# A change to a kernel

A Trainium2 kernel in raw Bass. Each change is traced through the code before it is run; then its result is given, and at the end why.

## The inputs

The reference program's inputs, by name, type and shape:

~~~text
L0_attn_hidden_states: float32 [1, 1024, 256]
L0_attn_Wq: float32 [256, 256]
L0_attn_Wk: float32 [256, 64]
L0_attn_Wv: float32 [256, 64]
L0_attn_Wo: float32 [256, 256]
L0_ffn_gate_w: float32 [60, 256]
L0_ffn_shared_gate_w: float32 [1, 256]
L0_ffn_w13: float32 [60, 352, 256]
L0_ffn_w2: float32 [60, 256, 176]
L0_ffn_se_gate_up_w: float32 [1408, 256]
L0_ffn_se_down_w: float32 [256, 704]
L0_c: float32 [1, 256]
L0_wmod: float32 [256, 1536]
~~~

## The kernel

This version passes the check below. Parts that the changes do not touch are left out, as marked.

~~~python
import concourse.bass as bass
# ... lines 2 to 8 stand in the diff
    P = 128
    NT, NC = S // P, D // P
    HD, NH, NG = 16, 16, 4
    HP = 32
    AR = 4 * HD
    BM = 2 * HD
    BR = BM + 2
    NP = NH // 2
    QKV = (NH + 2 * NG) * HD
    NE, TOPK = 60, 4
    I13 = w13_in.shape[2] // NC
    I = I13 // 2
# ... lines 21 to 26 left out
    MAXOV = (S * TOPK) // P - 1
    EPS = 1e-5
    RING = 10
    LAPS = NE // RING
    BUFS = 5
# ... lines 32 to 34 left out
    Q_FILL, O_FILL = [4 * LEAD + 1], []
    fills = 4 * LEAD + 1
    for n in range(STEPS):
# ... lines 38 to 41 left out
            O_FILL.append(fills)
        if n % NT == NT - 2 and n < STEPS - 2:
# ... lines 44 to 55 stand in the diff
            return ctx.enter_context(nc.sbuf_tensor(name, shape, dt))
        def ps(name, shape):
            return ctx.enter_context(nc.psum_tensor(name, shape, f32))
# ... lines 59 to 65 stand in the diff
        QT = sb("QT", [P, NP, S], bf16)
        QSB = sb("QSB", [P, NT, NH, AR], bf16)
        QTB = sb("QTB", [P, 2, 2, 512], bf16)
        KT = sb("KT", [P, NG, S], bf16)
        negm = sb("negm", [P, 2, 4, 4])
        SC = sb("SC", [P, 2048])
        VA = sb("VA", [P, NT, NG, HP])
        QSA = QS[:, 0:NT * NH * AR].rearrange("p (t h c) -> p t h c", t=NT, h=NH)
        QSf = QS[:, :].bitcast(f32)
# ... lines 75 to 97 left out
        mhalf = sb("mhalf", [P, NT])
        minus1 = sb("minus1", [P, 16])
# ... lines 100 to 117 stand in the diff
        KSB = hT[:, :, :].rearrange("p c s -> p (c s)").bitcast(bf16).rearrange("p (t g c) -> p t g c", t=NT, g=NG)
# ... lines 119 to 125 stand in the diff
        mask = SC[:, :].bitcast(bf16)[:, 4 * grid:5 * grid].rearrange("p (t e) -> p t e", t=NT)
        gt = SC[:, 3 * grid:3 * grid + NE * (NT - 1)].rearrange("p (e k) -> p e k", e=NE)
        gtmp = small[:, 0:2 * D].rearrange("p (k n) -> p k n", k=2)
        wog = wide[:, 0:NC * D].rearrange("p (c n) -> p c n", c=NC)
        AT = qkv[:, :, :].rearrange("p t n -> p (t n)")[:, 0:NT * D].rearrange("p (t n) -> p t n", t=NT)
        KTB = wide[:, NC * D:NC * D + NG * S // 2].bitcast(bf16).rearrange("p (g s) -> p g s", g=NG)
        QTf = QT[:, :, :].rearrange("p h s -> p (h s)").bitcast(f32)
        QSBf = QSB[:, :, :, :].rearrange("p t h c -> p (t h c)").bitcast(f32)
        SH = QTf[:, 0:NT * D].rearrange("p (t n) -> p t n", t=NT)
# ... lines 135 to 148 stand in the diff
        shh = [wide[:, ISH * (1 + b):ISH * (2 + b)] for b in range(2)]
        shT = wide[:, 3 * ISH:3 * ISH + NSC * P].rearrange("p (c n) -> p c n", c=NSC)
# ... lines 151 to 158 left out
        BANK = [EP[0][:, 0], EP[0][:, 1], EP[1][:, 0], EP[1][:, 1], M2[:, 0], M2[:, 1], PV[:, :], M3[:, :]]
        MR = [BANK[4], BANK[5], BANK[7]]
# ... lines 161 to 168 stand in the diff
        s_qkv, s_qkvev, s_rope, s_split, s_qs, s_qa = (sem(n) for n in ("s_qkv", "s_qkvev", "s_rope", "s_split", "s_qs", "s_qa"))
        s_kb, s_qb, s_neg, s_negh, s_div, s_rsum, s_minus1 = (sem(n) for n in ("s_kb", "s_qb", "s_neg", "s_negh", "s_div", "s_rsum", "s_minus1"))
        s_qk, s_qkd, s_qkA, s_qkD = (sem(n) for n in ("s_qk", "s_qkd", "s_qkA", "s_qkD"))
        m_fill, m_free, a_free, s_negm = sem("m_fill"), sem("m_free"), sem("a_free"), sem("s_negm")
# ... lines 173 to 179 stand in the diff
        o_ld = sem("o_ld")
        s_yg = [sem(f"s_yg{t}") for t in range(NT)]
        s_acc, s_fin, out_st, dv, s_xm, s_base, s_finp, s_weighted, s_raw = sem("s_acc"), sem("s_fin"), sem("out_st"), sem("dv"), sem("s_xm"), sem("s_base"), sem("s_finp"), sem("s_weighted"), sem("s_raw")
# ... lines 183 to 185 left out
        QK = [(0, "K", 0, 0), (0, "Q", 0, 0), (0, "K", 1, 0), (1, "K", 1, 0), (0, "Q", 0, 2), (0, "K", 0, 2),
              (1, "K", 0, 2), (1, "Q", 0, 0), (0, "K", 1, 2), (1, "K", 1, 2), (1, "Q", 0, 2), (0, "Q", 0, 4),
              (1, "Q", 0, 4), (0, "Q", 0, 6), (1, "Q", 0, 6)]
        QK_DVE = (1, "K", 0, 0)
        Q1_M, Q1_COPY = 3, 4
        K_LAST = 1 + max(n for n, item in enumerate(QK) if item[1] == "K")
# ... lines 192 to 199 left out
        def qk_evac(item, bank):
            h, kind, part, j = item
            dst = QT if kind == "Q" else (KT, KTB)[part]
# ... lines 203 to 205 left out
        def _(sp):
# ... lines 207 to 223 left out
            def load_pair(e, k):
                sp.dma_start(w13[:, k:k + 2, :], w13_in[bass.ds(e, 2), :, :].rearrange("e p n -> p e n")).then_inc(ld_w[k // 2], 16)
                sp.dma_start(w2[0:OWN, k // 2, 0, :], w2_in[bass.ds(e * I, OWN), :]).then_inc(ld_w[k // 2], 16)
                sp.dma_start(w2[:, k // 2, 2, :], w2_in[bass.ds(e * I + OWN, 2 * SHARED), :]).then_inc(ld_w[k // 2], 16)
# ... lines 228 to 275 stand in the diff
            for t in range(NT):
                sp.dma_start(YG[t], ychoice[TOPK * P * t:TOPK * P * (t + 1), :].rearrange("(p k) n -> p k n", k=TOPK)).then_inc(s_yg[t], 16)
# ... lines 278 to 286 left out
        def _(pool):
# ... lines 288 to 291 left out
            pool.affine_select(out=ident[:, :], in_=ident[:, :], compare_op=ALU.not_equal, fill=1.0,
                               base=0, pattern=[[-1, P]], channel_multiplier=1).then_inc(s_ident, 1)
# ... lines 294 to 306 left out
            for h in range(2):
                tt = slice(4 * h, 4 * h + 4)
# ... lines 309 to 319 left out
            def parts_of_q_in_B(h):
                tt = slice(4 * h, 4 * h + 4)
# ... lines 322 to 330 left out
            def divide(u):
# ... lines 332 to 338 left out
                pool.tensor_tensor(AT[:, 4 * qh:4 * qh + 4, 4 * HD * g:4 * HD * (g + 1)].rearrange("p t (j d) -> p t j d", j=4),
                                   o[:, :, :, 0:HD], rsum[:, u % 2].unsqueeze(3).to_broadcast([P, 4, 4, HD]), ALU.mult).then_inc(s_div, 1)
# ... lines 341 to 344 left out
            pool.wait_ge(s_split, 2)
            parts_of_q_in_B(0)
# ... lines 347 to 365 stand in the diff
            for h in range(2):
                tt = slice(4 * h, 4 * h + 4)
                pool.wait_ge(s_var2, h + 1)
                pool.tensor_tensor(rstd[:, tt], veps[:, tt], mhalf[:, 0:4], ALU.pow).then_inc(s_rstd, 1)
                pool.wait_ge(s_tr2, 2 * h + 2)
# ... lines 371 to 427 stand in the diff
                    ins = pool.tensor_tensor(x[:, t, :], x[:, t, :], YG[t][:, k, :], ALU.add)
                    if k < TOPK - 1:
                        ins.then_inc(s_acc, 1)
                        pool.wait_ge(s_acc, n * (TOPK - 1) + k + 1)
                ins.then_inc(s_finp, 1)
        @block.scalar
        def _(act):
            act.wait_ge(ld_c, 16)
            nc.scalar.activation(ccol[:, 1, :], ccol[:, 0, :], ACT.Exp, scale=-1.0).then_inc(s_ec, 1)
            def modulated(dst, bank, tp, k):
                for c in range(NC):
                    ins = nc.scalar.activation(dst[:, c, 256 * tp:256 * tp + 256].rearrange("p (t n) -> p t n", t=2),
                                               bank.rearrange("p (t c n) -> p t c n", t=2, c=NC)[:, :, c, :], ACT.Identity,
                                               scale=modc[:, k + 1, c:c + 1], bias=modc[:, k, c:c + 1])
# ... lines 442 to 466 left out
            for n, item in enumerate(QK):
# ... lines 468 to 475 left out
                dst, src = qk_evac(item, BANK[n % 4])
                nc.scalar.activation(dst, src, ACT.Copy).then_inc(s_qkA, 1)
            def take_B(u):
                act.wait_ge(m_fill, Q_FILL[u])
                src = MR[(Q_FILL[u] - 1) % 3].bitcast(bf16).rearrange("p (j s) -> p j s", j=2)
                nc.scalar.activation(QTB[0:AR + BR, u % 2], src[0:AR + BR], ACT.Copy).then_inc(a_free, 1)
            def take_output(u):
                act.wait_ge(m_fill, O_FILL[u])
                nc.scalar.activation(OT[:, :], MR[(O_FILL[u] - 1) % 3], ACT.Copy).then_inc(a_free, 1)
            def take_sums(u):
# ... lines 486 to 488 left out
                nc.scalar.activation(OT[:, :], PV[:, :], ACT.Copy).then_inc(s_atev, 1)
            def attention_T(tp):
                act.wait_ge(s_at, tp + 1)
                for c in range(NC):
                    ins = nc.scalar.activation(hT[:, c, 256 * tp:256 * tp + 256].rearrange("p (t n) -> p t n", t=2),
                                               BANK[AT_BANK[tp]].rearrange("p (t c n) -> p t c n", t=2, c=NC)[:, :, c, :], ACT.Copy)
                ins.then_inc(s_trev, 1)
# ... lines 496 to 507 stand in the diff
                nc.scalar.activation(probs[:, tt, :], probs[:, tt, :], ACT.Exp).then_inc(s_pe, 1)
            take_B(0)
            for n in range(STEPS):
                u, s = divmod(n, NT)
# ... lines 512 to 515 left out
                for p in range(2):
# ... lines 517 to 519 left out
                    nc.scalar.activation(PT[n % 3][:, 2 * p:2 * p + 2, :], EP[p][:, :, :], ACT.Exp, scale=HD ** -0.5).then_inc(e_done, 1)
# ... lines 521 to 526 left out
            rows_T2(0)
            rows_T2(1)
# ... lines 529 to 535 stand in the diff
            rows_T2(3)
            router_exp(1)
            nc.scalar.activation(sgate[:, 0, :], sgate[:, 1, :], ACT.Exp, scale=-1.0).then_inc(s_pe, 1)
            def shared_evac(t):
# ... lines 540 to 544 left out
                nc.scalar.activation(shT[0:SLAST, 5, :], BANK[5][0:SLAST, P:2 * P], ACT.Copy).then_inc(s_shT, 1)
# ... lines 546 to 549 left out
                nc.scalar.activation(shg.rearrange("p (a n) -> p a n", a=2), EP[0][:, :, 0:SHH], ACT.Silu).then_inc(s_silu, 1)
            act.wait_ge(s_raw, 1)
# ... lines 552 to 561 stand in the diff
                if not first:
                    act.wait_ge(m_h, e - 1)
                nc.scalar.activation(SL[b], BANK[b][:, 0:I], ACT.Silu).then_inc(m_silu, 1)
            for k in range(RING):
                silu(k, k % 2, first=k < 2)
            with act.Fori(1, LAPS - 1) as o:
                for k in range(RING):
# ... lines 569 to 575 stand in the diff
                    act.wait_ge(m_gu, i + (NE + 1))
                    act.wait_ge(m_h, i + NE)
                    nc.scalar.activation(SL[0], BANK[0][:, 0:I], ACT.Silu).then_inc(m_silu, 1)
            for t in range(EARLY, NT):
# ... lines 580 to 583 left out
            for t in POOL_TILES:
                act.wait_ge(s_yg[t], 16)
                for k in range(TOPK):
                    nc.scalar.activation(YG[t][:, k, :], YG[t][:, k, :], ACT.Copy, scale=top[:, t, k:k + 1]).then_inc(s_weighted, 1)
        @block.vector
        def _(dve):
            count = [0]
            def then(ins):
                count[0] += 1
                ins.then_inc(dv, 1)
                dve.wait_ge(dv, count[0])
# ... lines 595 to 626 left out
            for h in range(2):
                tt = slice(4 * h, 4 * h + 4)
# ... lines 629 to 663 left out
            dst, src = qk_evac(QK_DVE, BANK[6])
# ... lines 665 to 671 left out
            def row_max(k, heads):
# ... lines 673 to 675 left out
                for j in heads:
                    src = take()
# ... lines 678 to 730 left out
            def shared_mul(t):
                dve.wait_ge(s_silu, t + 1)
                dve.wait_ge(s_up, t + 1)
                if t >= 2:
                    dve.wait_ge(s_shtr, t - 1)
                nc.vector.tensor_tensor(shh[t % 2].rearrange("p (a n) -> p a n", a=2), shg.rearrange("p (a n) -> p a n", a=2),
                                        EP[1][:, :, 0:SHH], ALU.mult).then_inc(s_shh, 1)
            def shared_out(t):
                dve.wait_ge(s_dn, t + 1)
                nc.vector.scalar_tensor_tensor(out=SH[:, t, :], in0=BANK[6 + t % 2][:, 0:D], scalar=sgate[:, 0, t:t + 1],
                                               in1=MOD[:, 5, :], op0=ALU.mult, op1=ALU.mult).then_inc(s_sh, 1)
            lg = BANK[6][:, 0:NT * (NE + 1)].rearrange("p (t e) -> p t e", t=NT)
            sm = small
            mxl, sml = sm[:, 0:NT], sm[:, NT:2 * NT]
            def router(h):
                tt = slice(4 * h, 4 * h + 4)
                wide4 = lambda v: v[:, tt].unsqueeze(2).to_broadcast([P, 4, NE])
                dve.wait_ge(s_lg, h + 1)
                then(nc.vector.reduce_max(mxl[:, tt], lg[:, tt, 0:NE], AX.X))
                nc.vector.tensor_copy(sgate[:, 1, tt], lg[:, tt, NE])
                nc.vector.tensor_tensor(probs[:, tt, :], lg[:, tt, 0:NE], wide4(mxl), ALU.subtract).then_inc(s_ld, 1)
                dve.wait_ge(s_pe, 2 * h + 1)
# ... lines 753 to 759 left out
                then(ins)
                for t in range(4 * h, 4 * h + 4):
                    ins = nc.vector.max_index(topi[:, t, :], top[:, t, :], probs[:, t, :])
# ... lines 763 to 774 stand in the diff
            second_norm(1)
            router(1)
# ... lines 777 to 786 stand in the diff
            dve.wait_ge(s_cnt, 1)
            then(nc.vector.tensor_tensor(gt, cnt.unsqueeze(2).to_broadcast([P, NE, NT - 1]),
                                         thr.unsqueeze(1).to_broadcast([P, NE, NT - 1]), ALU.is_gt))
            then(nc.vector.reduce_sum(nov, gt, AX.X))
            then(nc.vector.tensor_tensor_scan(inc, ones[:, 0:NE], nov, 0.0, ALU.mult, ALU.add))
            then(nc.vector.tensor_tensor(off, inc, nov, ALU.subtract))
            then(nc.vector.tensor_scalar(off, off, float(P), float(P * (NE - 1)), ALU.mult, ALU.add))
            then(nc.vector.tensor_tensor(off, off, base, ALU.subtract))
            nc.vector.scalar_tensor_tensor(out=slot[:, :, :], in0=rank, scalar=float(P), in1=off.unsqueeze(1).to_broadcast([P, NT, NE]),
# ... lines 796 to 819 stand in the diff
                    nc.vector.tensor_copy(HST[b][:, 0:P], BANK[4 + b][:, 0:P])
# ... lines 821 to 824 left out
            def rows_T(e1, b):
                dve.wait_ge(m_xt, e1)
                nc.vector.tensor_copy(XGT[b], BANK[2 + b][:, 0:D]).then_inc(m_xtev, 1)
            def hidden(e1, b, pb):
                dve.wait_ge(m_silu, e1)
                nc.vector.tensor_tensor(HS[pb][:, I * b:I * b + I], SL[b], BANK[b][:, I:2 * I], ALU.mult).then_inc(m_h, 1)
            def result(e, k, sent):
                dve.wait_ge(m_y, e + 1)
                if sent is not None:
                    dve.wait_ge(y_st[k % BUFS], sent)
                nc.vector.tensor_tensor(YS[k % BUFS], BANK[6 + k % 2][:, 0:D], MOD[:, 5, :], ALU.mult).then_inc(m_yev, 1)
# ... lines 836 to 860 left out
                result(e, e, 16 * (e // BUFS))
# ... lines 862 to 868 stand in the diff
                    rows_T(i + (NE + 1), 0)
                    hidden(i + (NE + 1), 0, 0)
                    hidden_T(i + (NE // 2 + 1), 0, both=False)
# ... lines 872 to 885 left out
            dve.wait_ge(s_base, 1)
# ... lines 887 to 895 left out
        def _(pe):
            mm, tr = nc.tensor.matmul, nc.tensor.transpose
# ... lines 898 to 937 left out
            def transpose_qk(item, bank, done):
# ... lines 939 to 944 left out
                for i in range(2):
                    for t in range(4):
                        if kind == "Q":
                            src = QSA[:, 4 * h + t, 2 * (j + i):2 * (j + i) + 2, :].rearrange("p h c -> p (h c)")
                        else:
                            src = (KSA, KSB)[part][:, 4 * h + t, j + i, :]
# ... lines 951 to 973 left out
            def scores_for_max(k, heads):
# ... lines 975 to 977 left out
                for j in heads:
                    rows = slice(AR * (j % 2), AR * (j % 2) + AR)
# ... lines 980 to 999 left out
            def scores(n, p):
                u, tt = divmod(n, NT)
# ... lines 1002 to 1005 left out
                for i in range(2):
                    rows = slice(AR * i, AR * i + AR)
                    mm(EP[p][:, i, :], KT[rows, g, keys], QT[rows, 2 * g + p, queries], start=True, stop=False)
                for i in range(2):
                    rows = slice(AR * i, AR * i + BR)
                    ins = mm(EP[p][:, i, :], KTB[rows, g, keys], QTB[rows, u % 2, p, :], start=False, stop=True)
                ins.then_inc(e_fill, 1)
            def output(n):
                u, tt = divmod(n, NT)
# ... lines 1015 to 1121 left out
            def shared_T(t):
                pe.wait_ge(s_shh, t + 1)
                if t:
                    pe.wait_ge(s_shT, t)
                for c in range(NSC):
                    w = P if c < NSC - 1 else SLAST
                    ins = tr(BANK[4 + c // 4][0:w, (c % 4) * P:(c % 4 + 1) * P], shh[t % 2][:, c * P:c * P + w], I_)
                ins.then_inc(s_shtr, 1)
            def shared_down(t):
                pe.wait_ge(s_shT, t + 1)
                if t >= 2:
                    pe.wait_ge(s_sh, t - 1)
                else:
                    pe.wait_ge((s_cnt, s_slot)[t], 1)
# ... lines 1136 to 1139 left out
            shared_T(0)
            shared_in(1, 1, s_up)
            ranks()
            shared_in(2, 0, s_gate)
# ... lines 1144 to 1154 stand in the diff
                pe.wait_ge(ld, n)
                for c in range(NC):
                    ins = tr(BANK[2 + b][:, c * P:(c + 1) * P], XG[q][:, c * P:(c + 1) * P], I_)
                ins.then_inc(m_xt, 1)
# ... lines 1159 to 1211 left out
            pe.wait_ge(ld_w[0], 64 * LAPS + 48)
# ... lines 1213 to 1215 left out
            pe.wait_ge(m_yev, NE - 2)
            down_own(NE // 2, 1, RING // 2 - 1)
            hidden_T(NE + 1, 0, both=False)
            down_shared(1, RING // 2 - 1)
# ... lines 1220 to 1226 stand in the diff
                    rows(0, 0, o_ld, i * 64)
                    gate_up(i + (NE + 1), 0, 0)
                    hidden_T(i + (NE + 1), 0, both=False)
                    pe.wait_ge(m_yev, i + NE)
                    down_own(i + (NE // 2 + 1), 0, 0, experts=1)
                    down_shared(0, 0, experts=1)
            pe.wait_ge(m_yev, NE)
# ... lines 1234 to 1242 left out
def kernel(**inputs):
# ... lines 1244 to 1247 left out
    S, D = a["attn_hidden_states"].shape[1:]
    P, NC = 128, D // 128
    E, I2, _ = a["ffn_w13"].shape
    I = I2 // 2
# ... lines 1252 to 1254 left out
    table = lambda f: np.ascontiguousarray(f(ang).astype(np.float32).reshape(S // P, P, half // 2).transpose(1, 0, 2))
    arrays = {
# ... lines 1257 to 1265 left out
        "w13": a["ffn_w13"].reshape(E, I2, NC, P).transpose(0, 3, 2, 1).reshape(E, P, NC * I2),
        "w2": a["ffn_w2"].transpose(0, 2, 1).reshape(E * I, D),
    }
    arrays = {k: np.ascontiguousarray(v) for k, v in arrays.items()}
# ... lines 1270 to 1278 stand in the diff
    return np.asarray(r.results[0]["out"]).reshape(1, S, D)
~~~

## The check

Each version is built for the chip and then run in the instruction-level simulator with its race detector on. The run must end, and the outputs must be finite and agree with the reference within bounds. A version can fail by a data race, a semaphore race, a deadlock, NaN or inf, wrong values, a read of memory that it has not written, or a refusal by the build. The simulator fills memory that was never written with NaN and refuses most reads of bytes that still belong to an earlier tile. The race detector takes semaphore waits and drains, with what follows from them, as order. Queue order serves between TensorE's matmuls and transposes, except in the row-tile case below; on another engine it does not order a compute instruction's write after an earlier compute instruction's read, whatever the distance. It also counts as data races, when nothing orders them, two engines on one PSUM bank and 32-partition quadrant, reads included; two matmuls from different row tiles of one tiling mode into one bank and quadrant; and two Pool instructions in which different Q7 cores both read or both write the same 16 partitions, the cores being counted from each operand's start partition. A wait on an engine's compute instruction covers its earlier compute instructions. Most reads of SBUF or PSUM bytes last written under another tensor's name are refused, padding included.

## Change 1, to the kernel above

~~~diff
--- before.py
+++ after.py
@@ -2,7 +2,7 @@
 from concourse import mybir
 from contextlib import ExitStack
 def adaln_layer(nc, x_in, cos_in, sin_in, c_in, wmod_in, wqkv_in, wo_in, wr_in, segu_in, sedn_in,
-                w13_in, w2_in, xdisp, ychoice, out):
+                w13_in, w2_in, h2rows, ychoice, out):
     f32, bf16, i32, u32 = mybir.dt.float32, mybir.dt.bfloat16, mybir.dt.int32, mybir.dt.uint32
     ALU, ACT, AX = mybir.AluOpType, mybir.ActivationFunctionType, mybir.AxisListType
     S, D = x_in.shape
@@ -44,12 +44,10 @@
             fills += 1
             Q_FILL.append(fills)
         fills += half
-    EARLY = NT - 1
+    EARLY = NT - 2
     AT_BANK, WO_BANK, H2_BANK = (4, 5, 5, 7), (7, 4, 4, 5), (5, 7, 7, 4)
-    NB = xdisp.shape[0] // P
+    NB = NE + MAXOV
     POOL_TILES = (2, 5)
-    RW = D + 1
-    N_EMPTY = BUFS + 1
     ctx = ExitStack()
     with ctx:
         def sb(name, shape, dt=f32):
@@ -59,7 +57,7 @@
         def sem(name):
             return ctx.enter_context(nc.semaphore(name))
         x = sb("x", [P, NT, D])
-        xh = sb("xh", [P, NT, RW])
+        xh = sb("xh", [P, NT, D])
         hT = sb("hT", [P, NC, S])
         qkv = sb("qkv", [P, NT, QKV])
         QS = sb("QS", [P, 3 * 4 * 512 * 2], bf16)
@@ -100,18 +98,18 @@
         rstd = sb("rstd", [P, NT])
         mx = sb("mx", [P, 2, 4, 4, 2])
         rsum = sb("rsum", [P, 2, 4, 4])
-        iota_i = sb("iota_i", [P, NE], i32)
-        iotaf = sb("iotaf", [P, NE])
-        place_i = sb("place_i", [P, TOPK, NT], u32)
-        spare_i = sb("spare_i", [P, BUFS], u32)
+        iotaf = sb("iotaf", [P, P])
+        one_up = sb("one_up", [P, 1])
+        apart = sb("apart", [P, NB + BUFS - 1])
         zero = sb("zero", [P, 4], u32)
-        yplace = sb("yplace", [P, BUFS], u32)
+        tab = sb("tab", [P, 2, NB], u32)
         top = sb("top", [P, NT, 8])
         topi = sb("topi", [P, NT, 8], u32)
         topf = sb("topf", [P, NT, 8])
         sgate = sb("sgate", [P, 2, NT])
         slotk = sb("slotk", [P, NT * TOPK])
-        sloti = sb("sloti", [P, NT * TOPK], u32)
+        row = sb("row", [P, NT * TOPK])
+        blk = sb("blk", [P, NT * TOPK])
         novi = sb("novi", [1, 1], i32)
         ovei = sb("ovei", [1, MAXOV + 1], i32)
         KSA = SC[:, :].bitcast(bf16).rearrange("p (t g c) -> p t g c", t=NT, g=NG)
@@ -119,7 +117,6 @@
         crep = OT[:, 0:NC * P].rearrange("p (c n) -> p c n", c=NC)
         rt = xh[:, :, :].rearrange("p t n -> p (t n)")[:, 0:16 * (NH + NG) * 4].rearrange("p (k t n) -> p k t n", k=4, t=4)
         small = wqkv[:, :, :].rearrange("p c n -> p (c n)")
-        empty = SC[:, 0:BUFS * RW].rearrange("p (b n) -> p b n", b=BUFS)
         grid = NT * NE
         probs = SC[:, 0:grid].rearrange("p (t e) -> p t e", t=NT)
         slot = SC[:, grid:2 * grid].rearrange("p (t e) -> p t e", t=NT)
@@ -135,14 +132,16 @@
         OH = QTf[:, 2048:2048 + NT * TOPK * NE].rearrange("p (t k e) -> p t k e", t=NT, k=TOPK)
         PR = QSBf[:, 0:NT * TOPK * NE].rearrange("p (t k e) -> p t k e", t=NT, k=TOPK)
         h2T = QSBf[:, 2048:2048 + NC * S].rearrange("p (c s) -> p c s", c=NC)
-        rows3 = lambda v: v.rearrange("p (t n) -> p t n", t=NT)
-        XC = [xh, rows3(QSf[:, 0:NT * RW]), rows3(QSf[:, NT * RW:2 * NT * RW]),
-              rows3(qkv[:, :, :].rearrange("p t n -> p (t n)")[:, 0:NT * RW])]
+        hTf = hT[:, :, :].rearrange("p c s -> p (c s)")
+        by_row = KT[:, :, :].rearrange("p g s -> p (g s)").rearrange("p (i r) -> p i r", r=P)
+        by_block = hTf.bitcast(bf16)[:, 0:NT * TOPK * NB].rearrange("p (i b) -> p i b", b=NB)
+        values = qkv[:, :, :].rearrange("p t n -> p (t n)").bitcast(bf16)[:, 0:NT * TOPK * 2 * NB].rearrange("p (i v b) -> p i v b", v=2, b=NB)
+        tabf = hTf[:, 1472:1472 + 6 * NB].rearrange("p (k b) -> p k b", b=NB)
         at = [0]
         def carve(rows, width, n):
             at[0] += width * n
             return [QSf[0:rows, at[0] - width * (n - b):at[0] - width * (n - b) + width] for b in range(n)]
-        XG, YS, XGT = carve(P, RW, BUFS), carve(P, D, BUFS), carve(P, D, 2)
+        XG, YS, XGT = carve(P, D, BUFS), carve(P, D, BUFS), carve(P, D, 2)
         SL, HS, HST = carve(P, I, 2), carve(P, 2 * I, 2), carve(P, 3 * P, 2)
         wmod = wide[:, :].rearrange("p (c n) -> p c n", c=NC)
         shg = wide[:, 0:ISH]
@@ -161,8 +160,8 @@
         ld_x, ld_c, ld_rope, ld_mod = [sem("ld_x0"), sem("ld_x1")], sem("ld_c"), sem("ld_rope"), [sem("ld_mod0"), sem("ld_mod1")]
         ld_qkv, ld_wo, ld_wr, ld_sh = sem("ld_qkv"), sem("ld_wo"), sem("ld_wr"), sem("ld_sh")
         ld_w = [sem(f"ld_w{r}") for r in range(RING // 2)]
-        empty_st, empty_ok = sem("empty_st"), sem("empty_ok")
-        s_place, s_placed, s_xc, m_place = sem("s_place"), sem("s_placed"), sem("s_xc"), sem("m_place")
+        s_eq, s_one, s_lo, s_hi, s_cells, s_read, s_tab = (sem(n) for n in ("s_eq", "s_one", "s_lo", "s_hi", "s_cells", "s_read", "s_tab"))
+        h2_st, s_zero, m_next, s_over = sem("h2_st"), sem("s_zero"), sem("m_next"), sem("s_over")
         s_ident, s_const, s_iota, s_pad, s_rstd, s_va, s_ks = (sem(n) for n in ("s_ident", "s_const", "s_iota", "s_pad", "s_rstd", "s_va", "s_ks"))
         s_ec, s_crep, s_mod, s_modev, s_modc, s_mod1 = (sem(n) for n in ("s_ec", "s_crep", "s_mod", "s_modev", "s_modc", "s_mod1"))
         s_var, s_h, s_tr, s_trev = (sem(n) for n in ("s_var", "s_h", "s_tr", "s_trev"))
@@ -173,7 +172,7 @@
         e_fill, e_done, pv_step = sem("e_fill"), sem("e_done"), sem("pv_step")
         s_at, s_atev, s_wog, s_ao, s_x1 = (sem(n) for n in ("s_at", "s_atev", "s_wog", "s_ao", "s_x1"))
         s_var2, s_h2, s_tr2, s_tr2ev = (sem(n) for n in ("s_var2", "s_h2", "s_tr2", "s_tr2ev"))
-        s_lg, s_ld, s_pe, s_mask, s_rank, s_cnt, s_slot, s_disp = (sem(n) for n in ("s_lg", "s_ld", "s_pe", "s_mask", "s_rank", "s_cnt", "s_slot", "s_disp"))
+        s_lg, s_ld, s_pe, s_mask, s_rank, s_cnt, s_slot = (sem(n) for n in ("s_lg", "s_ld", "s_pe", "s_mask", "s_rank", "s_cnt", "s_slot"))
         s_gate, s_up, s_silu, s_shh, s_shtr, s_shT, s_dn, s_sh = (sem(n) for n in ("s_gate", "s_up", "s_silu", "s_shh", "s_shtr", "s_shT", "s_dn", "s_sh"))
         xg_ld, y_st = [sem(f"xg_ld{b}") for b in range(BUFS)], [sem(f"y_st{b}") for b in range(BUFS)]
         m_xt, m_xtev, m_gu, m_silu, m_h, m_ht, m_htev, m_y, m_yev = (sem(f"m_{n}") for n in ("xt", "xtev", "gu", "silu", "h", "ht", "htev", "y", "yev"))
@@ -228,48 +227,33 @@
                 sp.dma_start(w2[0:OWN, k // 2, 1, :], w2_in[bass.ds(e * I + OWN + 2 * SHARED, OWN), :]).then_inc(ld_w[k // 2], 16)
             for k in range(0, RING, 2):
                 load_pair(k, k)
-            sp.wait_ge(empty_ok, 2)
-            full = NB - NB % BUFS
-            for b in range(BUFS):
-                sp.dma_start(xdisp[0:full * P, :].rearrange("(a b p) n -> b p a n", b=BUFS, p=P)[b],
-                             empty[:, b, :].unsqueeze(1).to_broadcast([P, full // BUFS, RW])).then_inc(empty_st, 16)
-            sp.dma_start(xdisp[full * P:, :].rearrange("(b p) n -> p b n", p=P), empty[:, 0:NB - full, :]).then_inc(empty_st, 16)
-            def load_rows(e, b):
-                sp.dma_start(XG[b], xdisp[bass.ds(e * P, P), :]).then_inc(xg_ld[b], 16)
-            def expert(e, k, weights, rows):
-                if weights and k % 2 == 0:
+            for h in range(2):
+                sp.wait_ge(s_xm, 2 * h + 2)
+                sp.dma_start(h2rows[512 * h:512 * h + 512, :].rearrange("(t p) d -> p t d", p=P), xh[:, 4 * h:4 * h + 4, :]).then_inc(h2_st, 16)
+            def expert(e, k):
+                if k % 2 == 0:
                     sp.wait_ge(m_y, e - 2)
                     load_pair(e + 6, (k + 6) % RING)
-                if rows:
-                    sp.wait_ge(m_xt, e + 1)
-                    sp.wait_ge(m_place, e + 1)
-                    load_rows(e + BUFS, k % BUFS)
             def overflow_weights(b, done):
                 x = sp.value_load(ovei[0:1, bass.ds(b, 1)], min_val=0, max_val=NE - 1)
                 sp.dma_start(w13[:, 0, :], w13_in[bass.ds(x, 1), :, :].rearrange("e p n -> p (e n)")).then_inc(done, 16)
                 sp.dma_start(w2[0:OWN, 0, 0, :], w2_in[bass.ds(x * I, OWN), :]).then_inc(done, 16)
                 sp.dma_start(w2[0:SHARED, 0, 2, :], w2_in[bass.ds(x * I + OWN, SHARED), :]).then_inc(done, 16)
-            sp.wait_ge(s_disp, 16 * NT * TOPK)
-            for b in range(BUFS):
-                load_rows(b, b)
-            for k in range(RING):
-                expert(k, k, weights=k >= 4, rows=True)
+            for k in range(4, RING):
+                expert(k, k)
             with sp.Fori(1, LAPS - 1) as o:
                 for k in range(RING):
-                    expert(o * RING + k, k, weights=True, rows=True)
-            sp.wait_ge(s_slot, 3)
-            for e in range(NE - RING, NE + 1 - BUFS):
-                if e == NE - 6:
-                    sp.wait_ge(m_y, NE - RING + 2)
-                    overflow_weights(0, ld_w[0])
-                expert(e, e % RING, weights=e + 7 < NE, rows=True)
+                    expert(o * RING + k, k)
+            sp.wait_ge(s_over, 1)
+            for e in range(NE - RING, NE - 6):
+                expert(e, e % RING)
+            sp.wait_ge(m_y, NE - RING + 2)
+            overflow_weights(0, ld_w[0])
             nov = sp.value_load(novi[0:1, 0:1], min_val=1, max_val=MAXOV)
             with sp.If(nov > 1):
                 with sp.Fori(1, nov) as b:
                     sp.wait_ge(m_yev, b + NE)
-                    sp.wait_ge(m_place, b + NE)
                     overflow_weights(b, o_ld)
-                    sp.dma_start(XG[0], xdisp[bass.ds((b + NE) * P, P), :]).then_inc(o_ld, 16)
             for b in range(1, BUFS):
                 sp.wait_ge(y_st[b], 16 * (NE // BUFS))
             sp.wait_ge(y_st[0], nov * 16 + 16 * (NE // BUFS))
@@ -347,19 +331,23 @@
             pool.wait_ge(s_qs, 3)
             parts_of_q_in_B(1)
             minus_max(0)
-            pool.memset(zero[:, :], 0).then_inc(s_place, 1)
-            pool.iota(place_i[:, :, :], pattern=[[1, TOPK], [TOPK * P, NT]], base=0, channel_multiplier=TOPK).then_inc(s_place, 1)
-            pool.iota(spare_i[:, :], pattern=[[P, BUFS]], base=S * TOPK, channel_multiplier=1).then_inc(s_place, 1)
-            pool.wait_ge(s_qk, K_LAST)
-            pool.wait_ge(s_qkd, 1)
-            pool.memset(empty[:, :, 0:D], 0.0).then_inc(empty_ok, 1)
-            pool.wait_ge(s_place, 3)
-            pool.tensor_copy(empty[:, :, D].bitcast(u32), spare_i[:, :]).then_inc(empty_ok, 1)
+            pool.memset(zero[:, :], 0).then_inc(s_zero, 1)
             pool.affine_select(out=upper[:, :], in_=onesb[:, :], compare_op=ALU.is_gt, fill=0.0,
                                base=0, pattern=[[1, P]], channel_multiplier=-1).then_inc(s_const, 1)
-            pool.iota(iota_i[:, :], pattern=[[1, NE]], base=0, channel_multiplier=0).then_inc(s_iota, 1)
+            numbers = small[:, 5 * P:6 * P].bitcast(i32)
+            pool.wait_ge(s_qkvev, NT)
+            pool.iota(numbers, pattern=[[1, P]], base=0, channel_multiplier=0).then_inc(s_iota, 1)
             pool.wait_ge(s_iota, 1)
-            pool.tensor_copy(iotaf[:, :], iota_i[:, :]).then_inc(s_iota, 1)
+            pool.tensor_copy(iotaf[:, :], numbers).then_inc(s_iota, 1)
+            pool.wait_ge(s_iota, 2)
+            pool.iota(numbers[:, 0:1], pattern=[[0, 1]], base=1, channel_multiplier=1).then_inc(s_iota, 1)
+            pool.wait_ge(s_iota, 3)
+            pool.tensor_copy(one_up[:, :], numbers[:, 0:1]).then_inc(s_iota, 1)
+            pool.wait_ge(s_iota, 4)
+            pool.iota(numbers[:, 0:NB + BUFS - 1].rearrange("p (a b) -> p a b", b=BUFS), pattern=[[0, (NB + BUFS - 1) // BUFS], [P, BUFS]],
+                      base=S * TOPK, channel_multiplier=1).then_inc(s_iota, 1)
+            pool.wait_ge(s_iota, 5)
+            pool.tensor_copy(apart[:, :], numbers[:, 0:NB + BUFS - 1]).then_inc(s_iota, 1)
             for u in range(U - 1):
                 minus_max(u + 1)
                 divide(u)
@@ -371,57 +359,56 @@
                 pool.tensor_tensor(xh[:, tt, 0:D], xh[:, tt, 0:D], MOD[:, 4:5, :].to_broadcast([P, 4, D]), ALU.mult).then_inc(s_xm, 1)
                 pool.wait_ge(s_xm, 2 * h + 1)
                 pool.tensor_tensor(xh[:, tt, 0:D], xh[:, tt, 0:D], MOD[:, 3:4, :].to_broadcast([P, 4, D]), ALU.add).then_inc(s_xm, 1)
-            pool.wait_ge(s_at, NT // 2)
-            for k in range(TOPK):
-                pool.tensor_copy(XC[k][:, :, D].bitcast(u32), place_i[:, k, :]).then_inc(s_placed, 1)
-            pool.wait_ge(empty_st, 16 * N_EMPTY)
-            pool.wait_ge(s_placed, TOPK)
-            pool.wait_ge(s_xc, 2)
-            pool.wait_ge(s_slot, 1)
-            pool.wait_ge(s_xm, 4)
-            for t in range(NT):
-                if t == 2:
-                    pool.wait_ge(s_slot, 2)
-                for k in range(TOPK):
-                    i = t * TOPK + k
-                    pool.indirect_dma_start(out=xdisp, out_offset=bass.IndirectOffsetOnAxis(ap=sloti[:, i:i + 1], axis=0),
-                                            in_=XC[k][:, t, :], in_offset=None).then_inc(s_disp, 16)
-            pool.wait_ge(s_sh, EARLY)
-            pool.tensor_tensor(x[:, 0:EARLY, :], x[:, 0:EARLY, :], SH[:, 0:EARLY, :], ALU.add).then_inc(s_base, 1)
-            def place(e, b, ld, n, sent):
-                pool.wait_ge(ld, n)
-                if sent is not None:
-                    pool.wait_ge(y_st[b], sent)
-                pool.tensor_tensor(yplace[:, b:b + 1], XG[b][:, D:RW].bitcast(u32), zero[:, 0:1], ALU.add).then_inc(m_place, 1)
-            def send(e, b, placed, dummy=1):
-                pool.wait_ge(m_place, placed)
+            for h in range(2):
+                ch = slice(16 * h, 16 * h + 16)
+                pool.wait_ge(s_eq, h + 1)
+                pool.tensor_tensor(values[:, ch, 0, :], by_block[:, ch, :], iotaf[:, ch].unsqueeze(2).to_broadcast([P, 16, NB]), ALU.mult).then_inc(s_hi, 1)
+            def rows_of(e, b, done):
+                pool.indirect_dma_start(out=XG[b], out_offset=None, in_=h2rows,
+                                        in_offset=bass.IndirectOffsetOnAxis(ap=tab[:, 0, e:e + 1], axis=0),
+                                        bounds_check=S - 1, oob_is_err=False).then_inc(done, 16)
+            def send(e, b):
+                pool.indirect_dma_start(out=ychoice, out_offset=bass.IndirectOffsetOnAxis(ap=tab[:, 1, e:e + 1], axis=0),
+                                        in_=YS[b], in_offset=None, bounds_check=S * TOPK - 1, oob_is_err=False).then_inc(y_st[b], 16)
+            BEHIND = 6
+            pool.wait_ge(h2_st, 32)
+            pool.wait_ge(s_tab, 2)
+            for e in range(NE + 1 + BEHIND):
+                if e < BUFS:
+                    rows_of(e, e, xg_ld[e])
+                    continue
+                if e <= NE:
+                    pool.wait_ge(m_xt, e - BUFS + 1)
+                    rows_of(e, e % BUFS, xg_ld[e % BUFS])
+                if e == BUFS:
+                    pool.wait_ge(s_sh, EARLY)
+                    pool.tensor_tensor(x[:, 0:EARLY, :], x[:, 0:EARLY, :], SH[:, 0:EARLY, :], ALU.add).then_inc(s_base, 1)
+                if e == BEHIND + BUFS:
+                    pool.wait_ge(s_tab, 3)
+                if BEHIND + BUFS <= e:
+                    pool.wait_ge(m_yev, e - BEHIND - BUFS + 1)
+                    send(e - BEHIND - BUFS, (e - BEHIND - BUFS) % BUFS)
+            for e in range(NE + 1 - BUFS, NE + 1):
                 pool.wait_ge(m_yev, e + 1)
-                pool.tensor_tensor(zero[:, dummy:dummy + 1], zero[:, 0:1], zero[:, 0:1], ALU.add)
-                pool.indirect_dma_start(out=ychoice, out_offset=bass.IndirectOffsetOnAxis(ap=yplace[:, b:b + 1], axis=0),
-                                        in_=YS[b], in_offset=None).then_inc(y_st[b], 16)
-            AHEAD = 2
-            for e in range(AHEAD):
-                place(e, e, xg_ld[e], 16, None)
-            for e in range(BUFS):
-                lap, b = divmod(e + AHEAD, BUFS)
-                place(e + AHEAD, b, xg_ld[b], 16 * lap + 16, 16 * lap if lap else None)
-                send(e, e, e + AHEAD + 1)
-            with pool.Fori(1, NE // BUFS - 1) as o:
-                for k in range(BUFS):
-                    lap, b = divmod(k + AHEAD, BUFS)
-                    place(o * BUFS + (k + AHEAD), b, xg_ld[b], o * 16 + 16 * (lap + 1), o * 16 + 16 * lap)
-                    send(o * BUFS + k, k, o * BUFS + (k + AHEAD + 1))
-            for e in range(NE - BUFS, NE + 1):
-                if e + AHEAD <= NE:
-                    lap, b = divmod(e + AHEAD, BUFS)
-                    place(e + AHEAD, b, xg_ld[b], 16 * lap + 16, 16 * lap)
-                send(e, e % BUFS, min(e + AHEAD, NE) + 1, 1 + max(e + AHEAD - NE, 0))
-            pool.wait_ge(s_slot, 3)
+                send(e, e % BUFS)
+            pool.wait_ge(s_over, 1)
             nov = pool.value_load(novi[0:1, 0:1], min_val=1, max_val=MAXOV)
             with pool.If(nov > 1):
                 with pool.Fori(1, nov) as i:
-                    place(i + NE, 0, o_ld, i * 64, i * 16 + 16 * (NE // BUFS))
-                    send(i + NE, 0, i + (NE + 1))
+                    n = MAXOV - 1
+                    late, spare = tab[:, :, NE:NB], small[:, 0:2 * n].bitcast(u32).rearrange("p (k b) -> p k b", k=2)
+                    nil = zero[:, 0:1].unsqueeze(2).to_broadcast([P, 2, n])
+                    pool.wait_ge(y_st[0], i * 16 + 16 * (NE // BUFS))
+                    pool.tensor_tensor(spare, late[:, :, 1:n + 1], nil, ALU.add).then_inc(m_next, 1)
+                    pool.wait_ge(m_next, i * 2 - 1)
+                    pool.tensor_tensor(late[:, :, 0:n], spare, nil, ALU.add).then_inc(m_next, 1)
+                    pool.wait_ge(m_next, i * 2)
+                    pool.tensor_tensor(zero[:, 1:2], zero[:, 0:1], zero[:, 0:1], ALU.add)
+                    rows_of(NE, 0, o_ld)
+                    pool.wait_ge(m_yev, i + (NE + 1))
+                    pool.tensor_tensor(zero[:, 2:3], zero[:, 0:1], zero[:, 0:1], ALU.add)
+                    send(NE, 0)
+            pool.wait_ge(s_base, 1)
             for n, t in enumerate(POOL_TILES):
                 pool.wait_ge(s_weighted, TOPK * (n + 1))
                 for k in range(TOPK):
@@ -496,12 +483,6 @@
             def rows_T2(tp):
                 act.wait_ge(s_tr2, tp + 1)
                 modulated(h2T, BANK[H2_BANK[tp]], tp, 3).then_inc(s_tr2ev, 1)
-            def row_copies(h):
-                act.wait_ge(s_xm, 2 * h + 2)
-                tt = slice(4 * h, 4 * h + 4)
-                for k in range(1, TOPK):
-                    ins = nc.scalar.activation(XC[k][:, tt, 0:D], xh[:, tt, 0:D], ACT.Copy)
-                ins.then_inc(s_xc, 1)
             def router_exp(h):
                 act.wait_ge(s_ld, h + 1)
                 tt = slice(4 * h, 4 * h + 4)
@@ -529,7 +510,6 @@
             router_exp(0)
             attention_T(2)
             attention_T(3)
-            row_copies(0)
             act.wait_ge(s_gate, 1)
             nc.scalar.activation(shg.rearrange("p (a n) -> p a n", a=2), EP[0][:, :, 0:SHH], ACT.Copy).then_inc(s_raw, 1)
             rows_T2(2)
@@ -552,10 +532,14 @@
             nc.scalar.activation(shg, shg, ACT.Silu).then_inc(s_silu, 1)
             shared_silu(1)
             shared_evac(0)
-            row_copies(1)
             for t in range(2, EARLY):
                 shared_silu(t)
                 shared_evac(t - 1)
+                if t < 4:
+                    ch = slice(16 * (t - 2), 16 * (t - 2) + 16)
+                    act.wait_ge(s_iota, 4)
+                    act.wait_ge(s_eq, t - 1)
+                    nc.scalar.activation(values[:, ch, 1, :], by_block[:, ch, :], ACT.Copy, scale=one_up[:, 0:1]).then_inc(s_lo, 1)
             shared_evac(EARLY - 1)
             def silu(e, b, first=False):
                 act.wait_ge(m_gu, e + 1)
@@ -569,7 +553,7 @@
                     silu(o * RING + k, k % 2)
             for e in range(NE - RING, NE + 1):
                 silu(e, e % 2)
-            act.wait_ge(s_slot, 3)
+            act.wait_ge(s_over, 1)
             nov = act.value_load(novi[0:1, 0:1], min_val=1, max_val=MAXOV)
             with act.If(nov > 1):
                 with act.Fori(1, nov) as i:
@@ -763,12 +747,11 @@
                 then(ins)
                 then(nc.vector.tensor_copy(topf[:, tt, :], topi[:, tt, :]))
                 for t in range(4 * h, 4 * h + 4):
-                    ins = nc.vector.tensor_tensor(OH[:, t], iotaf[:, :].unsqueeze(1).to_broadcast([P, TOPK, NE]),
+                    ins = nc.vector.tensor_tensor(OH[:, t], iotaf[:, 0:NE].unsqueeze(1).to_broadcast([P, TOPK, NE]),
                                                   topf[:, t, 0:TOPK].unsqueeze(2).to_broadcast([P, TOPK, NE]), ALU.is_equal)
                 then(ins)
                 nc.vector.tensor_reduce(out=mask[:, tt, :], in_=OH[:, tt].rearrange("p t k e -> p t e k"), axis=AX.X, op=ALU.max).then_inc(s_mask, 1)
-            dve.wait_ge(empty_st, 16 * N_EMPTY)
-            dve.wait_ge(s_iota, 2)
+            dve.wait_ge(s_iota, 6)
             second_norm(0)
             take_output()
             router(0)
@@ -777,10 +760,11 @@
             then(nc.vector.tensor_scalar(sgate[:, 1, :], sgate[:, 0, :], 1.0, None, ALU.add))
             then(nc.vector.reciprocal(sgate[:, 0, :], sgate[:, 1, :]))
             shared_mul(1)
-            cnt, nov, inc, off, base = (sm[:, 64 * (k + 1):64 * (k + 1) + NE] for k in range(5))
+            cnt, nov, inc, off = (sm[:, 64 * (k + 1):64 * (k + 1) + NE] for k in range(4))
+            base = sm[:, 4 * P:4 * P + NE]
             thr = sm[:, 400:400 + NT - 1]
             nc.vector.tensor_scalar(thr, iotaf[:, 1:NT], float(P), None, ALU.mult)
-            then(nc.vector.tensor_scalar(base, iotaf[:, :], float(P), None, ALU.mult))
+            then(nc.vector.tensor_scalar(base, iotaf[:, 0:NE], float(P), None, ALU.mult))
             dve.wait_ge(s_rank, 1)
             rank = BANK[7][:, 0:NT * NE].rearrange("p (t e) -> p t e", t=NT)
             nc.vector.tensor_copy(cnt, BANK[6][:, 0:NE]).then_inc(s_cnt, 1)
@@ -796,24 +780,56 @@
                                            op0=ALU.is_ge, op1=ALU.mult)
             then(nc.vector.tensor_tensor(probs[:, :, :], rank, base.unsqueeze(1).to_broadcast([P, NT, NE]), ALU.add))
             then(nc.vector.tensor_tensor(slot[:, :, :], slot[:, :, :], probs[:, :, :], ALU.add))
-            for a, b in ((0, 2), (2, NT)):
-                k = slice(TOPK * a, TOPK * b)
-                then(nc.vector.tensor_tensor(PR[:, a:b], OH[:, a:b], slot[:, a:b, :].unsqueeze(2).to_broadcast([P, b - a, TOPK, NE]), ALU.mult))
-                then(nc.vector.reduce_sum(slotk[:, k], PR[:, a:b].rearrange("p t k e -> p (t k) e"), AX.X))
-                nc.vector.tensor_copy(sloti[:, k], slotk[:, k]).then_inc(s_slot, 1)
-                if a == 0:
-                    shared_mul(2)
-                    shared_out(0)
+            def whole(dst, src, n, done, count):
+                then(nc.vector.tensor_scalar(dst, src, 0.5 * (1 - n), 1.0 / n, ALU.add, ALU.mult))
+                then(nc.vector.tensor_scalar(dst, dst, float(3 * 2 ** 22), None, ALU.add))
+                nc.vector.tensor_scalar(dst, dst, -float(3 * 2 ** 22), None, ALU.add).then_inc(done, 1)
+                dve.wait_ge(done, count)
+            def choices(h):
+                tt, ch = slice(4 * h, 4 * h + 4), slice(16 * h, 16 * h + 16)
+                then(nc.vector.tensor_tensor(PR[:, tt], OH[:, tt], slot[:, tt, :].unsqueeze(2).to_broadcast([P, 4, TOPK, NE]), ALU.mult))
+                then(nc.vector.reduce_sum(slotk[:, ch], PR[:, tt].rearrange("p t k e -> p (t k) e"), AX.X))
+                whole(blk[:, ch], slotk[:, ch], P, s_slot, h + 1)
+                then(nc.vector.scalar_tensor_tensor(out=row[:, ch], in0=blk[:, ch], scalar=-float(P), in1=slotk[:, ch], op0=ALU.mult, op1=ALU.add))
+                nc.vector.tensor_tensor(by_block[:, ch, :], iotaf[:, 0:NB].unsqueeze(1).to_broadcast([P, 16, NB]),
+                                        blk[:, ch].unsqueeze(2).to_broadcast([P, 16, NB]), ALU.is_equal).then_inc(s_eq, 1)
+                nc.vector.tensor_tensor(by_row[:, ch, :], iotaf[:, :].unsqueeze(1).to_broadcast([P, 16, P]),
+                                        row[:, ch].unsqueeze(2).to_broadcast([P, 16, P]), ALU.is_equal).then_inc(s_one, 1)
+            def table():
+                both = tabf[:, 0:2, :].rearrange("p k b -> p (k b)")
+                hi, lo, none, k, token, tile = (tabf[:, n, :] for n in range(6))
+                dve.wait_ge(s_cells, 1)
+                nc.vector.tensor_copy(both, BANK[5][:, 256:256 + 2 * NB]).then_inc(s_read, 1)
+                dve.wait_ge(s_read, 1)
+                nc.vector.tensor_scalar(none, lo, 0.0, None, ALU.is_equal)
+                whole(tile, hi, TOPK, s_tab, 1)
+                nc.vector.scalar_tensor_tensor(out=k, in0=tile, scalar=-float(TOPK), in1=hi, op0=ALU.mult, op1=ALU.add)
+                nc.vector.tensor_tensor(apart[:, 0:NB], apart[:, 0:NB], none, ALU.mult)
+                then(nc.vector.scalar_tensor_tensor(out=token, in0=tile, scalar=float(P), in1=lo, op0=ALU.mult, op1=ALU.add))
+                then(nc.vector.tensor_scalar(token, token, -1.0, None, ALU.add))
+                nc.vector.tensor_tensor(lo, token, apart[:, 0:NB], ALU.add)
+                then(nc.vector.scalar_tensor_tensor(out=hi, in0=token, scalar=float(TOPK), in1=apart[:, 0:NB], op0=ALU.mult, op1=ALU.add))
+                nc.vector.tensor_copy(tab[:, 0, :], lo).then_inc(s_tab, 1)
+                then(nc.vector.scalar_tensor_tensor(out=hi, in0=none, scalar=float(TOPK), in1=hi, op0=ALU.mult, op1=ALU.add))
+                then(nc.vector.tensor_tensor(hi, hi, k, ALU.add))
+                nc.vector.tensor_copy(tab[:, 1, :], hi).then_inc(s_tab, 1)
+            choices(0)
+            shared_mul(2)
+            shared_out(0)
+            choices(1)
+            shared_out(1)
+            shared_mul(3)
+            shared_out(2)
+            table()
+            for t in range(4, EARLY):
+                shared_mul(t)
+                shared_out(t - 1)
             nc.vector.tensor_scalar(novi[0:1, 0:1], inc[0:1, NE - 1:NE], 1.0, None, ALU.max)
             ove = PR.rearrange("p t k e -> p (t k) e")[0:1, 0:MAXOV]
             then(nc.vector.tensor_tensor(ove, inc[0:1, :].unsqueeze(1).to_broadcast([1, MAXOV, NE]),
                                          iotaf[0:1, 0:MAXOV].unsqueeze(2).to_broadcast([1, MAXOV, NE]), ALU.is_le))
             then(nc.vector.reduce_sum(slotk[0:1, 0:MAXOV], ove, AX.X))
-            nc.vector.tensor_scalar(ovei[0:1, 0:MAXOV], slotk[0:1, 0:MAXOV], float(NE - 1), None, ALU.min).then_inc(s_slot, 1)
-            shared_out(1)
-            for t in range(3, EARLY):
-                shared_mul(t)
-                shared_out(t - 1)
+            nc.vector.tensor_scalar(ovei[0:1, 0:MAXOV], slotk[0:1, 0:MAXOV], float(NE - 1), None, ALU.min).then_inc(s_over, 1)
             def hidden_T(p1, b, both=True):
                 dve.wait_ge(m_ht, p1)
                 if both:
@@ -862,7 +878,7 @@
             hidden_T(NE // 2 + 1, 0, both=False)
             for e in (NE - 2, NE - 1, NE):
                 result(e, e, 16 * (e // BUFS))
-            dve.wait_ge(s_slot, 3)
+            dve.wait_ge(s_over, 1)
             nov_r = dve.value_load(novi[0:1, 0:1], min_val=1, max_val=MAXOV)
             with dve.If(nov_r > 1):
                 with dve.Fori(1, nov_r) as i:
@@ -1144,11 +1160,30 @@
             shared_T(1)
             shared_in(2, 1, s_up)
             shared_down(0)
+            def cells(h):
+                pe.wait_ge(s_one, h + 1)
+                pe.wait_ge(s_lo, h + 1)
+                pe.wait_ge(s_hi, h + 1)
+                if h == 0:
+                    pe.wait_ge(s_shT, 3)
+                for i in range(16 * h, 16 * h + 16):
+                    ins = mm(BANK[5][:, 256:256 + 2 * NB], by_row[:, i, :], values[:, i].rearrange("p v b -> p (v b)"),
+                             start=i == 0, stop=i == NT * TOPK - 1)
+                if h == 1:
+                    ins.then_inc(s_cells, 1)
             for t in range(3, EARLY):
                 shared_in(t, 0, s_gate)
                 shared_down(t - 2)
-                shared_T(t - 1)
+                if t == 4:
+                    cells(1)
+                else:
+                    shared_T(t - 1)
                 shared_in(t, 1, s_up)
+                if t == 3:
+                    cells(0)
+                if t == 4:
+                    pe.wait_ge(s_read, 1)
+                    shared_T(t - 1)
             shared_down(EARLY - 2)
             shared_T(EARLY - 1)
             def rows(b, q, ld, n):
@@ -1220,7 +1255,7 @@
             pe.wait_ge(m_yev, NE - 1)
             down_own(NE // 2 + 1, 0, 0, experts=1)
             down_shared(0, 0, experts=1)
-            pe.wait_ge(s_slot, 3)
+            pe.wait_ge(s_over, 1)
             nov = pe.value_load(novi[0:1, 0:1], min_val=1, max_val=MAXOV)
             with pe.If(nov > 1):
                 with pe.Fori(1, nov) as i:
@@ -1270,9 +1305,8 @@
     nc = bacc.Bacc("TRN2", target_bir_lowering=False, num_devices=1)
     f32 = mybir.dt.float32
     args = [nc.dram_tensor("in_" + k, v.shape, f32, kind="ExternalInput").ap() for k, v in arrays.items()]
-    rows = (E + S * 4 // P - 1) * P
     tables = [nc.dram_tensor(k, shape, f32, kind="Internal").ap() for k, shape in
-              (("xdisp", (rows, D + 1)), ("ychoice", (S * 4 + 5 * P, D)))]
+              (("h2rows", (S, D)), ("ychoice", (S * 4, D)))]
     o = nc.dram_tensor("out", (S, D), f32, kind="ExternalOutput").ap()
     adaln_layer(nc, *args, *tables, o)
     r = run_bass_kernel_spmd(nc, [{"in_" + k: v for k, v in arrays.items()}], core_ids=[0])
~~~

### Trace

1. Inventory, in diff order.
   - Arguments: `xdisp` becomes `h2rows`. `EARLY` goes from 7 to 6 and NB = 60 + 31 = 91. RW, `empty` and the XC copies go.
   - Tiles: xh shrinks. `iotaf` widens, and `one_up`, `apart`, `tab`, `row`, `blk` are new. Views `by_row` (KT), `by_block` and `tabf` (hT), `values` (qkv) are new.
   - Semaphores: s_eq, s_one, s_lo, s_hi, s_cells, s_read, s_tab, h2_st, s_zero, m_next, s_over.
   - SP: stores h2rows; row loads are gone.
   - Pool: iotas, `values` half 0, gathers and bounded scatters.
   - ACT: row copies go, `values` half 1 comes.
   - DVE: `whole`, `choices`, `table`.
   - PE: `cells` in bank 5. Host: DRAM shapes change.

2. Do the views fit? D=256, S=1024, NT=8, NC=2, NG=4. KT holds 4096 bf16 and by_row needs 32·128 = 4096. by_block needs 32·91 = 2912 bf16 = 1456 floats, and tabf runs 1472..2018 of 2048. values needs 5824 of 6144 bf16. `numbers` is small[640:768], and wqkv has 2·384 = 768. `apart` has 95 = 19·5 columns, which fits 128. Tile growth is about 1 KiB.

3. Are the old contents dead? by_row, by_block and values are first written after DVE passed `s_rank`. PE's rank work follows both masks, hence the logits, attention scores, AT transposes and output projection. PE completes matmuls in program order. Pool and ACT write `values` after `s_eq`. That covers the removed `s_at` wait.

4. SC: the `empty_st`, `s_qk` and `s_qkd` waits go with `empty`. The router first writes probs after `s_lg`, which PE issues after the K transposes that read KSA. The first writer of SC therefore remains ordered.

5. Pool iotas. `wait_ge(s_qkvev, NT)` precedes the first write over wqkv. s_iota runs 1..6, each write or read of `numbers` preceded by a wait for the previous count. DVE waits 6 and ACT waits 4 for one_up. Nobody waits on `s_zero`; could Pool read an unordered zero? Pool's later s_iota waits cover the earlier memset.

6. Arithmetic of `whole`. For n=128: value 127 gives 63.5/128 = 0.496, rounding to 0; 128 gives 0.504, rounding to 1. For n=4: hi=0 gives -0.375, 3 gives 0.375, 4 gives 0.625, so 0, 0, 1. Adding 3·2^22 leaves an ulp of 1. Each step is followed by a DVE wait.

7. The table. `by_row` one-hots select row r, and `values` carry index i ≤ 31 and p+1 ≤ 128, both exact in bf16. Every filled cell gets one contribution. Filled: token = 128·tile + lo − 1, second index 4·token + k. Empty: hi=lo=0, token=-1, apart = 4096+128b+p, so first index is apart−1 ≥ 4095 > 1023. The second is -4+apart+4 = apart ≥ 4096 > 4095. Both are skipped by the bounds, and neither is negative when cast to u32.

8. In-place order in `table()`: `none`, `k` and the `apart` update are followed by `then(token)`, whose wait covers them. `lo` is rewritten after two waits; `hi` is rewritten after k read it. tab[:,0] is copied after the wait covering lo. s_tab becomes 1, 2, 3, matching Pool's waits 2 and 3.

9. Bank 5. shared_T writes columns 0..255 there and ACT evacuates them. cells(0) waits `s_shT` 3, so evacuation of tile 2 has ended. cells(0) starts with `start=True`; before cells(1) PE does shared_in(4,0) in EP[0] and shared_down(2) in bank 6. No transpose intervenes to clear has_written bits. cells(1) ends at s_cells, DVE copies, and PE waits `s_read` before shared_T(3). ACT's evacuation of tile 3 needs that transpose. No collision.

10. Deadlock around cells? PE at t=3 has issued shared_T(2) and shared_in(3,1) before cells(0). ACT: silu(2), evac(1), s_lo=1, silu(3), evac(2), s_lo=2. DVE: choices(0), mul(2), out(0), choices(1), out(1), mul(3), out(2), table. out(1) needs shared_down(1), already issued, gated by s_slot 1, now raised inside choices(0) after the bank 7 reads. out(2) needs shared_down(2), issued before cells(1). table needs cells(1), which needs s_lo, s_hi, s_one 2, all raised earlier. mul(4) needs s_shtr 3, from shared_T(2). The cycle does not form.

11. h2rows. SP stores half h after `s_xm` 2h+2; Pool waits h2_st 32, the full count of both. xh rows then lie at 128t+p, matching token.

12. Gathers skip empty rows, so what does PE read there? XG covers QSf[0:1280], inside QSA's 4096 floats, so the bytes were written under the name QS. `PT[0]` lies over them, so they hold the attention's last `ACT.Exp` results, which are finite floats. The garbage rows stay separate and their outputs are never scattered. On later trips the skipped rows hold old token rows, or still those bytes where no earlier trip filled them.

13. Pool loop. e=0..4 gather; e=5 waits m_xt 1 and gathers; e=11 waits m_yev 1 and sends 0; e=60 gathers 60, sends 49; e=66 sends 55; then 56..60. y_st[0] gets 13·16 = 208 = 16·12+16, as SP expects. Can Pool block on m_xt while DVE waits for a send? Before send(s), PE must transpose expert s+6; results through s+4 can be evacuated. PE likely transposes the rows of later experts ahead of `down_own`, so transposes lead. The full PE loop is left out.

14. At e=5 Pool waits `s_sh` 6. shared_out(5) lies in omitted lines and the late ACT loop uses `range(EARLY, NT)`; tiles 6 and 7 cannot be traced further. POOL_TILES 2 and 5 remain below 6.

15. Weights. The printed SP ends at e=50, 52 loading 56, 58, then the overflow weights after m_y 52, as before. `s_over` replaces s_slot 3 on all readers of novi and ovei.

16. Overflow trip i. SP adds 48 and Pool 16 to o_ld, making PE's i·64. Trip 1 waits y_st[0] ≥ 208, so the previous send has landed and its gather was consumed. The shift goes through `spare` with m_next 2i−1 and 2i. The adds are all u32, which the Trainium skill says GPSIMD does exactly. The next increments follow m_yev, hence PE's wait was passed.

17. Operand rules: cells uses bf16 on both sides, 182 columns in one bank; Pool touches no PSUM; `scale` takes a [P,1] operand.

18. Weighing. No fault survives. The riskiest access is bank 5's shared use, closed by `pe.wait_ge(s_shT, 3)` and `pe.wait_ge(s_read, 1)`. Residual risk lies in the two late shared tiles and the omitted pipeline. The forecast is that the version should pass.

Verdict before the run: it passes the check (chance of passing: 77 in 100).

### Result

The version passed the check.

## Why change 1 passed

A near version failed with a data race:

~~~text
RaceCondition: Single-core race (core 0)
READ(x) without proper synchronization with prior op WRITE(x) which is Pool instruction #86, but this READ is only synchronized with Pool instructions through #79.
Prior Instruction I-559 :  PL TensorTensor wait:S[s_sh]>=6 out=[dt.float32@x_set:[[2048, 128], [1, 1536]]] in=[dt.float32@x_set:[[2048, 128], [1, 1536]], dt.float32@QT_set:[[4096, 128], [1, 1536]]] op=AluOpType.add  update:S[s_base]++1
Current Instruction I-1071 :  PL TensorTensor wait:S[s_weighted]>=4 out=[dt.float32@x_set+512:[[2048, 128], [1, 256]]] in=[dt.float32@x_set+512:[[2048, 128], [1, 256]], dt.float32@w13_set+2048:[[7040, 128], [1, 256]]] op=AluOpType.add  update:S[s_acc]++1
~~~

From that version to this one:

~~~diff
--- before.py
+++ after.py
@@ -409,4 +409,5 @@
                     pool.tensor_tensor(zero[:, 2:3], zero[:, 0:1], zero[:, 0:1], ALU.add)
                     send(NE, 0)
+            pool.wait_ge(s_base, 1)
             for n, t in enumerate(POOL_TILES):
                 pool.wait_ge(s_weighted, TOPK * (n + 1))
~~~

The place most easily broken is Pool's second read of `x`. At e == BUFS Pool runs `pool.tensor_tensor(x[:, 0:EARLY, :], ...)` with `.then_inc(s_base, 1)`. In the tail it reads `x[:, t, :]` for t = 2 and 5, both below EARLY = 6. The added `pool.wait_ge(s_base, 1)` sits between them and makes the add complete first.

The near version lacked exactly this line. Its message pairs I-559, the add updating s_base, with I-1071, the first accumulation into `x_set+512` (t = 2). The add is Pool instruction #86, but the read was synchronized only through #79. The waits on `s_weighted`, `m_yev` and `m_xt` follow other engines and did not bring in #86. The `m_next` waits would, but they stand inside `pool.If(nov > 1)`; that the tested path went around them is likely, not shown.

Before the change, `send` held `pool.wait_ge(m_place, placed)`, a wait on later Pool adds, and a wait on an engine's compute instruction covers its earlier compute instructions. Removing `place` removed that cover.

The deciding rule comes from the check and the message: Pool's queue order alone does not make this read follow the write. For two consecutive Pool instructions the skill pages warn only about a different core's partitions; here both operands start at partition 0, so harm on a chip is unclear (not run).

The trace in hindsight. The forecast was right, though no step tested the access that the near version failed on. Step 14 came nearest: it looked at the `s_sh` wait and POOL_TILES, but did not ask what orders Pool's tail read of `x` after Pool's own add. No step listed the removed `m_place` waits.

Step 7 is false in "apart = 4096+128b+p": the iota pattern repeats five blocks, so the value is 4096 + 128·(b mod 5) + p. The bounds conclusion stands, since the least value is still 4096.

Steps 13 and 14 rest partly on left-out lines, the PE loop and shared tiles 6 and 7; the pass settles both for this run.

To carry over. When a change removes a Pool helper that waited on Pool's own increments, list every earlier Pool write that those waits covered and check that each later Pool read of the same bytes still has a wait on Pool's completion on the path without the conditional block.
